# A change to a kernel

A Trainium2 kernel in raw Bass. Each change is traced through the code before it is run; then its result is given, and at the end why.

## The inputs

From the reference program:

~~~python
kernel_name = 'mk_gnn_preln_d1_gnn_r64_351d08'
_drawn_inputs = setup_inputs
def setup_inputs(seed: int=0):
    np.random.seed(seed)
    _w = jnp.asarray
    def _rec_inputs():
        import jax
        import jax.numpy as jnp
        _gk = jax.random.key(seed)
        x = -0.0001006 + 1 * jax.random.normal(jax.random.fold_in(_gk, 1), (100000, 96), jnp.float32)
        src = jax.random.randint(jax.random.fold_in(_gk, 2), (25000,), 0, 100000, jnp.int32)
        dst = jax.random.randint(jax.random.fold_in(_gk, 3), (25000,), 0, 100000, jnp.int32)
        _o = jnp.argsort(dst, stable=True)
        src = src[_o]
        dst = dst[_o]
        edge_attr_64 = 0.000189758 + 1.00013 * jax.random.normal(jax.random.fold_in(_gk, 11), (25000, 64), jnp.float32)
        return (x, src, dst, edge_attr_64)
    x, src, dst, edge_attr_64 = _rec_inputs()
    def _L0_gnn_setup():
        import jax, jax.numpy as jnp
        import numpy as np
        N, E = (50000, 12500)
        NODE_DIM, EDGE_DIM = (96, 64)
        IN_DIM = 2 * NODE_DIM + EDGE_DIM
        key = jax.random.key(seed)
        k = jax.random.split(key, 7)
        h = jax.random.normal(k[0], (N, NODE_DIM), dtype=jnp.float32)
        edge_index = jax.random.randint(k[1], (2, E), 0, N, dtype=jnp.int64)
        edge_attr = jax.random.normal(k[2], (E, EDGE_DIM), dtype=jnp.float32)
        s = 1.0 / np.sqrt(IN_DIM)
        W_e = jax.random.uniform(k[3], (IN_DIM, NODE_DIM), jnp.float32, -s, s)
        b_e = jax.random.uniform(k[4], (NODE_DIM,), jnp.float32, -s, s)
        W_n = jax.random.uniform(k[5], (IN_DIM, NODE_DIM), jnp.float32, -s, s)
        b_n = jax.random.uniform(k[6], (NODE_DIM,), jnp.float32, -s, s)
        return {'h': h, 'edge_index': edge_index, 'edge_attr': edge_attr, 'W_e': W_e, 'b_e': b_e, 'W_n': W_n, 'b_n': b_n}
    _L0_gnn_all = _L0_gnn_setup()
    _L0_gnn_in = {k: v for k, v in _L0_gnn_all.items() if k in ('W_e', 'b_e', 'W_n', 'b_n')}
    del _L0_gnn_all
    return {'x': x, 'src': src, 'dst': dst, 'edge_attr_64': edge_attr_64, 'L0_gnn_W_e': _L0_gnn_in['W_e'], 'L0_gnn_b_e': _L0_gnn_in['b_e'], 'L0_gnn_W_n': _L0_gnn_in['W_n'], 'L0_gnn_b_n': _L0_gnn_in['b_n']}
def setup_inputs(seed=0):
    import zlib
    import numpy as np
    out = dict(_drawn_inputs(seed))
    spreads = {}
    factors = {'L0_gnn_b_e': 28.764, 'L0_gnn_b_n': 21.866}
    for name, (base, spread) in spreads.items():
        noise = np.random.default_rng([zlib.crc32(name.encode()), seed]).standard_normal(out[name].shape)
        drawn = base * np.exp(spread * noise) if base else spread * noise
        out[name] = jnp.asarray(drawn.astype(out[name].dtype))
    for name, factor in factors.items():
        out[name] = (out[name] * factor).astype(out[name].dtype)
    return out
~~~

## The kernel

This version passes the check below. Parts that the changes do not touch are left out, as marked.

~~~python
import concourse.bass as bass
from concourse import mybir
from contextlib import ExitStack
FP32 = mybir.dt.float32
I32 = mybir.dt.int32
ALU = mybir.AluOpType
ACT = mybir.ActivationFunctionType
AX = mybir.AxisListType
P = 128
NODES, D = 100000, 96
EDGES, DE = 25000, 64
IN = 2 * D + DE
TILES = -(-EDGES // P)
TB = 4
STEPS = TILES // TB
LAST_EDGES = EDGES - (TILES - 1) * P
# ... lines 17 to 24 stand in the diff
SLACK = AHEAD * CHUNK - (TB - 1) * (CHUNK // TB)
assert STEPS * TB == TILES and OUTER * NS + 1 == STEPS and STEPS * CHUNK >= NODES > (STEPS - 1) * CHUNK
def build(nc, x, src, dst, edge_attr, w_e, b_e, w_n, b_n, out, count_table):
    ctx = ExitStack()
    with ctx:
        def sb(name, shape, dt=FP32):
            return ctx.enter_context(nc.sbuf_tensor(name, shape, dt))
        def pb(name, shape):
            return ctx.enter_context(nc.psum_tensor(name, shape, FP32))
        def sem(name):
            return ctx.enter_context(nc.semaphore(name))
        def sems(name):
            return [sem(f"{name}{u}") for u in range(NS)]
        ident = sb("ident", [P, P])
        ones = sb("ones", [P, P])
        later = sb("later", [P, P])
        weights = sb("weights", [P, 2, 2 * D])
        bias = sb("bias", [1, 2 * D])
# ... lines 43 to 52 left out
        violations = sb("violations", [P, 1])
        skip = sb("skip", [P, 1])
        flag = sb("flag", [P, 1], I32)
        dst_col = sb("dst_col", [P, 1 + TILES])
        next_col = sb("next_col", [P, TILES])
        gather_f = sb("gather_f", [P, TILES + (NS - 1) * TB, 2])
        scatter_f = sb("scatter_f", [P, TILES])
        gather_idx = [sb(f"gather_idx{u}", [P, TB, 2], I32) for u in range(NS)]
        scatter_idx = [sb(f"scatter_idx{u}", [P, TB], I32) for u in range(NS)]
        node_x = [sb(f"node_x{u}", [P, R, D]) for u in range(NS)]
        node_out = [sb(f"node_out{u}", [P, R, D]) for u in range(NS)]
# ... lines 64 to 70 stand in the diff
        stats = sb("stats", [P, ROWS, 6])
        half_diff = sb("half_diff", [P, ROWS])
        mean2 = [sb(f"mean2_{u}", [P, ROWS]) for u in range(NS)]
        sq_sum = sb("sq_sum", [P, ROWS])
        diff_sq = sb("diff_sq", [P, ROWS])
        var96 = sb("var96", [P, ROWS])
        log_var = sb("log_var", [P, ROWS])
        rough = sb("rough", [P, ROWS])
# ... lines 79 to 98 stand in the diff
        r_mask = sb("r_mask", [P, 1])
        r_count = sb("r_count", [P, 1])
        r_count_new = sb("r_count_new", [P, 1])
        r_inv = sb("r_inv", [P, 1])
# ... lines 103 to 118 stand in the diff
        s_prep = sem("s_prep")
        s_cols = sem("s_cols")
        s_cols_out = sem("s_cols_out")
        s_viol = sem("s_viol")
        s_viol_ps = sem("s_viol_ps")
        s_flag = sem("s_flag")
        s_ones = sem("s_ones")
        node_loaded = sems("node_loaded")
        edge_loaded = sems("edge_loaded")
        across_loaded = sems("across_loaded")
        gathered = sems("gathered")
        node_stored = sems("node_stored")
        scattered = sems("scattered")
        gather_idx_ready = sem("gather_idx_ready")
        stats_done = sem("stats_done")
        parts_done = sem("parts_done")
        diff_sq_done = sem("diff_sq_done")
        var_done = sem("var_done")
        log_var_done = sem("log_var_done")
        rough_done = sem("rough_done")
        newton1_done = sem("newton1_done")
        newton2_done = sem("newton2_done")
# ... lines 141 to 158 stand in the diff
        sum_done = sem("sum_done")
        count_done = sem("count_done")
        inv_done = sem("inv_done")
        final_done = sem("final_done")
        pool_go = sem("pool_go")
        r_zeroed = sem("r_zeroed")
        r_written = sem("r_written")
        r_diag_done = sem("r_diag_done")
        r_across_done = sem("r_across_done")
        r_same_done = sem("r_same_done")
        r_later_done = sem("r_later_done")
        r_sum_done = sem("r_sum_done")
# ... lines 171 to 177 left out
        def steps(eng, step, tail, peeled=1):
            for i in range(NS * peeled):
                step(i, i // NS, i % NS)
            with eng.Fori(peeled, OUTER) as o:
                for u in range(NS):
                    step(o * NS + u, o, u)
            for i in range(STEPS - 1, STEPS + tail):
                step(i, i // NS, i % NS)
        def back(i, o, u, n):
            return i - n, o - (1 if n % NS > u else 0) - n // NS, (u - n) % NS
        def runs_step(i):
            return not isinstance(i, int) or 0 <= i < STEPS
        def wait(eng, semaphore, value):
            if not isinstance(value, int) or value > 0:
                eng.wait_ge(semaphore, value)
        def chunk_of(t, i):
            if isinstance(i, int):
                first = min(i * CHUNK, NODES - CHUNK)
                return t[first:first + CHUNK, :].rearrange("(p r) d -> p r d", p=P)
            v = t[0:(STEPS - 1) * CHUNK, :].rearrange("(c p r) d -> c p r d", p=P, r=R)
            return v[bass.ds(i, 1), :, :, :].rearrange("a p r d -> (a p) r d")
        WHOLE = (STEPS - 1) * TB * P
        @block.sync
        def _(sp):
            sp.wait_ge(s_pad, 1)
            half = P * P
            full = (TILES - 1) * P
            for n, (t, shift_by) in enumerate(((dst, 0), (dst, 1), (src, 0))):
                sp.dma_start(index_rows[:, n, 0, :], t[shift_by:shift_by + half].rearrange("(t e) -> t e", e=P)).then_inc(s_load, 16)
                sp.dma_start(index_rows[0:TILES - 1 - P, n, 1, :],
                             t[half + shift_by:full + shift_by].rearrange("(t e) -> t e", e=P)).then_inc(s_load, 16)
                k = LAST_EDGES - shift_by
                sp.dma_start(index_rows[TILES - 1 - P:TILES - P, n, 1, 0:k],
                             t[full + shift_by:EDGES].rearrange("(a e) -> a e", a=1)).then_inc(s_load, 16)
            def step(i, o, u):
                j, oj, uj = back(i, o, u, NS)
                if runs_step(j):
                    wait(sp, node_sum_done, j + 1)
                    if isinstance(j, int) and j == STEPS - 1:
                        sp.wait_ge(node_stored[(j - 1) % NS], 16 * ((j - 1) // NS + 1))
                    sp.dma_start(chunk_of(out, j), node_out[uj][:, :, :]).then_inc(node_stored[uj], 16)
                if runs_step(i):
                    sp.dma_start(node_x[u][:, :, :], chunk_of(x, i)).then_inc(node_loaded[u], 16)
                    wait(sp, trans_done[1], i - NS + 1)
                    wait(sp, same_done, i - NS + 1)
                    if isinstance(i, int) and i == STEPS - 1:
                        t0, m = WHOLE, (TB - 1) * P
                        sp.dma_start(concat[u][:, 0:TB - 1, 2 * D:IN],
                                     edge_attr[t0:t0 + m, :].rearrange("(t p) f -> p t f", p=P)).then_inc(edge_loaded[u], 16)
                        sp.dma_start(concat[u][0:LAST_EDGES, TB - 1, 2 * D:IN],
                                     edge_attr[t0 + m:EDGES, :]).then_inc(edge_loaded[u], 16)
                        a = dst_across[u][:, :, :].rearrange("p t e -> p (t e)")
                        sp.dma_start(a[:, 0:EDGES - t0], dst[t0:EDGES].partition_broadcast(P)).then_inc(across_loaded[u], 16)
                    else:
                        ev = edge_attr[0:WHOLE, :].rearrange("(b t p) f -> b p t f", t=TB, p=P)
                        dv = dst[0:WHOLE].rearrange("(b e) -> b e", e=TB * P)
                        if isinstance(i, int):
# ... lines 235 to 238 left out
                        sp.dma_start(concat[u][:, :, 2 * D:IN], e_src).then_inc(edge_loaded[u], 16)
                        sp.dma_start(dst_across[u][:, :, :].rearrange("p t e -> p (t e)"),
                                     d_src.partition_broadcast(P)).then_inc(across_loaded[u], 16)
            steps(sp, step, NS)
            for u in range(NS):
                sp.wait_ge(node_stored[u], 16 * ((STEPS - 1 - u) // NS + 1))
        @block.gpsimd
        def _(pool):
            nc.gpsimd.memset(ident[:, :], 0.0).then_inc(s_const, 1)
            nc.gpsimd.memset(ones[:, :], 1.0).then_inc(s_const, 1)
            for b in range(2):
                nc.gpsimd.iota(limit_i[:, b:b + 1], pattern=[[0, 1]], base=(CHUNK // TB) * P * b + SLACK,
                               channel_multiplier=CHUNK // TB).then_inc(s_const, 1)
            pool.wait_ge(s_const, 4)
            nc.gpsimd.affine_select(out=ident[:, :], in_=ident[:, :], compare_op=ALU.not_equal, fill=1.0, base=0,
                                    pattern=[[-1, P]], channel_multiplier=1).then_inc(s_const, 1)
            nc.gpsimd.affine_select(out=later[:, :], in_=ones[:, :], compare_op=ALU.is_gt, fill=0.0, base=0,
                                    pattern=[[-1, P]], channel_multiplier=1).then_inc(s_const, 1)
            def step(i, o, u):
                if runs_step(i):
                    wait(pool, gather_idx_ready, i + 1)
                    wait(pool, base_done, i - NS + 1)
                    pool.sem_inc(pool_go, 1)
                    for t in range(TB):
                        for side in range(2):
                            nc.gpsimd.indirect_dma_start(
# ... lines 265 to 275 stand in the diff
                    pool.sem_inc(pool_go, 1)
                    for t in range(TB):
                        nc.gpsimd.indirect_dma_start(
# ... lines 279 to 292 stand in the diff
                    nc.gpsimd.indirect_dma_start(out=r_count[:, :], out_offset=None, in_=count_table,
                                                 in_offset=bass.IndirectOffsetOnAxis(ap=r_gather[:, :], axis=0)
                                                 ).then_inc(r_gathered, 16)
                    pool.wait_ge(r_new_done, t + 1)
                    pool.sem_inc(pool_go, 1)
                    nc.gpsimd.indirect_dma_start(out=count_table, in_=r_count_new[:, :], in_offset=None,
                                                 out_offset=bass.IndirectOffsetOnAxis(ap=r_scatter[:, :], axis=0),
                                                 bounds_check=NODES - 1, oob_is_err=False).then_inc(r_written, 16)
                    pool.wait_ge(r_written, t * 16 + 32)
                with pool.Fori(0, TILES) as t:
                    pool.wait_ge(r_idx_done, t + TILES + 1)
                    pool.sem_inc(pool_go, 1)
                    nc.gpsimd.indirect_dma_start(out=r_count[:, :], out_offset=None, in_=count_table,
# ... lines 306 to 309 left out
                                                 ).then_inc(r_gathered, 16)
                    pool.wait_ge(r_new_done, t + TILES + 1)
                    pool.sem_inc(pool_go, 1)
                    nc.gpsimd.indirect_dma_start(out=out, in_=r_row_new[:, :], in_offset=None,
                                                 out_offset=bass.IndirectOffsetOnAxis(ap=r_scatter[:, :], axis=0),
                                                 bounds_check=NODES - 1, oob_is_err=False).then_inc(r_written, 16)
                    pool.wait_ge(r_written, t * 16 + 16 * TILES + 32)
        @block.scalar
        def _(act):
            for n, w in enumerate((w_e, w_n)):
# ... lines 320 to 365 stand in the diff
            nc.vector.memset(index_rows[:, 2, :, :], 0).then_inc(s_pad, 1)
            nc.vector.memset(dst_col[:, 0:1], -1.0).then_inc(s_pad, 1)
            nc.vector.memset(gather_f[:, TILES:, :], 0.0)
            nc.vector.memset(messages[:, :, D:D + 1], 1.0).then_inc(s_ones, 1)
            dve.wait_ge(s_load, 16 * 13)
            dve.wait_ge(s_const, 6)
            chain = [0]
            def link(ins):
                chain[0] += 1
                ins.then_inc(s_prep, 1)
                dve.wait_ge(s_prep, chain[0])
            nc.vector.tensor_copy(limit[:, :], limit_i[:, :])
            link(nc.vector.tensor_copy(index_rows_f[:, :, :, :], index_rows[:, :, :, :]))
            dst_r, next_r = index_rows_f[:, 0, :, :], index_rows_f[:, 1, :, :]
            nc.vector.tensor_tensor(broken[:, :, :], dst_r, next_r, ALU.is_gt)
            link(nc.vector.tensor_scalar(real[:, :, :], dst_r, PAD, None, ALU.is_lt))
            for b in range(2):
                last = nc.vector.scalar_tensor_tensor(out=ahead[:, b, :], in0=dst_r[:, b, :], scalar=limit[:, b:b + 1],
                                                      in1=real[:, b, :], op0=ALU.is_ge, op1=ALU.mult)
            link(nc.vector.tensor_tensor(runs[:, :], dst_r[:, :, 0], dst_r[:, :, P - 1], ALU.is_equal))
            link(nc.vector.tensor_tensor(broken[:, :, :], broken[:, :, :], ahead[:, :, :], ALU.add))
            link(nc.vector.tensor_tensor(runs[:, :], runs[:, :], real[:, :, 0], ALU.mult))
            nc.vector.tensor_reduce(broken_sum[:, :], broken[:, :, :], AX.XY, ALU.add)
            link(nc.vector.tensor_reduce(runs_sum[:, :], runs[:, :], AX.X, ALU.add))
            nc.vector.tensor_tensor(violations[:, :], broken_sum[:, :], runs_sum[:, :], ALU.add).then_inc(s_viol, 1)
            cols = cols_ps[:, :, :].rearrange("p b e -> p (b e)")
            dve.wait_ge(s_cols, 1)
            nc.vector.tensor_copy(dst_col[:, 1:1 + TILES], cols[:, 0:TILES]).then_inc(s_cols_out, 1)
            dve.wait_ge(s_cols_out, 1)
            nc.vector.tensor_scalar(gather_f[:, 0:TILES, 1], dst_col[:, 1:1 + TILES], float(NODES - 1), None, ALU.min)
            dve.wait_ge(s_cols, 2)
            nc.vector.tensor_tensor(next_col[:, :], dst_col[:, 1:1 + TILES], cols[:, 0:TILES], ALU.is_equal).then_inc(s_cols_out, 1)
            dve.wait_ge(s_cols, 3)
            link(nc.vector.tensor_copy(gather_f[:, 0:TILES, 0], cols[:, 0:TILES]))
            dve.wait_ge(s_viol_ps, 1)
            link(nc.vector.tensor_scalar(skip[:, :], r_ps[:, 0:1], 0.5, None, ALU.is_gt))
            nc.vector.tensor_copy(flag[:, :], skip[:, :]).then_inc(s_flag, 1)
            link(nc.vector.tensor_scalar(next_col[:, :], next_col[:, :], skip[:, 0:1], PAD, ALU.max, ALU.mult))
            link(nc.vector.tensor_tensor(scatter_f[:, :], next_col[:, :], dst_col[:, 1:1 + TILES], ALU.add))
            def gather_columns(i, u):
                cols4 = bass.ds(i * TB, TB) if not isinstance(i, int) else slice(i * TB, (i + 1) * TB)
                nc.vector.tensor_copy(gather_idx[u][:, :, :], gather_f[:, cols4, :]).then_inc(gather_idx_ready, 1)
            for u in range(NS):
                gather_columns(u, u)
            def tiles_of(i, first=0):
                if isinstance(i, int):
# ... lines 412 to 417 stand in the diff
                    if not isinstance(n, int) or n < STEPS:
                        gather_columns(n, u)
                    for r in range(2 * TB):
                        nc.vector.bn_stats(stats[:, r, :], edge_x[u][:, r // 2, r % 2, :])
                    dve.wait_ge(node_loaded[u], o * 16 + 16)
                    for r in range(R):
                        last = nc.vector.bn_stats(stats[:, 2 * TB + r, :], node_x[u][:, r, :])
                    last.then_inc(stats_done, 1)
                    wait(dve, stats_done, i + 1)
                    nc.vector.tensor_tensor(half_diff[:, :], stats[:, :, 1], stats[:, :, 4], ALU.subtract).then_inc(parts_done, 1)
                    nc.vector.scalar_tensor_tensor(out=sq_sum[:, :], in0=stats[:, :, 2], scalar=D * EPS, in1=stats[:, :, 5],
                                                   op0=ALU.add, op1=ALU.add).then_inc(parts_done, 1)
                    nc.vector.tensor_tensor(mean2[u][:, :], stats[:, :, 1], stats[:, :, 4], ALU.add).then_inc(parts_done, 1)
                    wait(dve, parts_done, i * 3 + 3)
                    nc.vector.tensor_tensor(diff_sq[:, :], half_diff[:, :], half_diff[:, :], ALU.mult).then_inc(diff_sq_done, 1)
# ... lines 433 to 498 stand in the diff
                dve.wait_ge(r_mask_done, n * 2 + 2)
# ... lines 500 to 506 stand in the diff
                    nc.vector.tensor_tensor(r_count_new[:, :], r_count[:, :], r_ps[:, D:D + 1], ALU.add).then_inc(r_new_done, 1)
                with dve.Fori(0, TILES) as t:
                    tile_indices(t, t + TILES)
                    dve.wait_ge(r_gathered, t * 32 + 16 * TILES + 32)
                    nc.vector.tensor_scalar(r_count_new[:, :], r_count[:, :], 1.0, None, ALU.max).then_inc(r_clamped, 1)
                    dve.wait_ge(r_clamped, t + 1)
                    nc.vector.reciprocal(r_inv[:, :], r_count_new[:, :]).then_inc(r_inv_done, 1)
                    dve.wait_ge(r_inv_done, t + 1)
                    nc.vector.scalar_tensor_tensor(out=r_row_new[:, :], in0=r_ps[:, 0:D], scalar=r_inv[:, 0:1], in1=r_row[:, :],
                                                   op0=ALU.mult, op1=ALU.add).then_inc(r_new_done, 1)
        @block.tensor
        def _(pe):
            pe.wait_ge(s_const, 6)
            pe.wait_ge(s_prep, 1)
            for n, row in enumerate((0, 1, 2)):
                if n:
                    pe.wait_ge(s_cols_out, n)
                nc.tensor.transpose(cols_ps[:, 0, :], index_rows_f[:, row, 0, :], ident[:, :])
                k = TILES - P
                nc.tensor.transpose(cols_ps[:, 1, 0:k], index_rows_f[0:k, row, 1, :], ident[0:k, 0:k]).then_inc(s_cols, 1)
            pe.wait_ge(s_viol, 1)
            nc.tensor.matmul(r_ps[:, 0:1], ones[:, :], violations[:, :], start=True, stop=True).then_inc(s_viol_ps, 1)
# ... lines 529 to 557 stand in the diff
                    wait(pe, final_done, j)
                    for t in range(TB):
                        if isinstance(j, int):
                            cur, prev = messages[:, j * TB + t, :], messages[:, max(j * TB + t - 1, 0), :]
                        else:
                            cur = messages[:, bass.ds(j * TB + t, 1), :].rearrange("p a c -> p (a c)")
                            prev = messages[:, bass.ds(j * TB + (t - 1), 1), :].rearrange("p a c -> p (a c)")
# ... lines 565 to 580 stand in the diff
                with pe.Fori(0, TILES) as t:
                    tile_sums(t, t + TILES)
_INS = ["x", "src", "dst", "edge_attr_64", "L0_gnn_W_e", "L0_gnn_b_e", "L0_gnn_W_n", "L0_gnn_b_n"]
def kernel(**inputs):
    import numpy as _np
    import concourse.bacc as _bacc
    from concourse import mybir as _mybir
    from concourse.bass_utils import run_bass_kernel_spmd as _run
    nc = _bacc.Bacc("TRN2", target_bir_lowering=False, num_devices=1)
    arrays, args = {}, []
# ... lines 591 to 594 left out
    out = nc.dram_tensor("out", (NODES, D), FP32, kind="ExternalOutput").ap()
    count_table = nc.dram_tensor("count_table", (NODES, 1), FP32, kind="Internal").ap()
    build(nc, *args, out, count_table)
    return _run(nc, [arrays], core_ids=[0]).results[0]["out"]
~~~

## The check

Each version is built for the chip and then run in the instruction-level simulator with its race detector on. The run must end, and the outputs must be finite and agree with the reference within bounds. A version can fail by a data race, a semaphore race, a deadlock, NaN or inf, wrong values, a read of memory that it has not written, or a refusal by the build. The simulator fills memory that was never written with NaN and refuses most reads of bytes that still belong to an earlier tile. The race detector takes semaphore waits and drains, with what follows from them, as order. Queue order serves between TensorE's matmuls and transposes, except in the row-tile case below; on another engine it does not order a compute instruction's write after an earlier compute instruction's read, whatever the distance. It also counts as data races, when nothing orders them, two engines on one PSUM bank and 32-partition quadrant, reads included; two matmuls from different row tiles of one tiling mode into one bank and quadrant; and two Pool instructions in which different Q7 cores both read or both write the same 16 partitions, the cores being counted from each operand's start partition. A wait on an engine's compute instruction covers its earlier compute instructions. Most reads of SBUF or PSUM bytes last written under another tensor's name are refused, padding included.

## Change 1, to the kernel above

~~~diff
--- before.py
+++ after.py
@@ -17,8 +17,9 @@
 R = 16
 CHUNK = P * R
 ROWS = 2 * TB + R
-NS = 3
+NS = 4
 OUTER = (STEPS - 1) // NS
+BY_DVE = 5
 PAD = float(1 << 20)
 AHEAD = 2
 EPS = 1e-5
@@ -64,7 +65,7 @@
         edge_x = [sb(f"edge_x{u}", [P, TB, 2, D]) for u in range(NS)]
         concat = [sb(f"concat{u}", [P, TB, IN]) for u in range(NS)]
         dst_across = [sb(f"dst_across{u}", [P, TB, P], I32) for u in range(NS)]
-        base = [sb(f"base{u}", [P, TB, D]) for u in range(NS)]
+        base = [sb(f"base{u}", [P, TB, D]) for u in range(2)]
         final = [sb(f"final{u}", [P, TB, D]) for u in range(NS)]
         rstd = [sb(f"rstd{u}", [P, ROWS]) for u in range(NS)]
         shift = [sb(f"shift{u}", [P, ROWS]) for u in range(NS)]
@@ -79,20 +80,19 @@
         rough_sq = sb("rough_sq", [P, ROWS])
         correction = sb("correction", [P, ROWS])
         concat_t = sb("concat_t", [P, 2, 2, 2, P])
-        relu_n = sb("relu_n", [P, TB, D])
-        exp_both = sb("exp_both", [P, TB, 2 * D])
-        log_n = sb("log_n", [P, TB, D])
-        gate_den = sb("gate_den", [P, TB, D])
+        magnitude = sb("magnitude", [P, TB, 2 * D])
+        log1p = sb("log1p", [P, TB, 2 * D])
+        log_gate = sb("log_gate", [P, TB, D])
         gate = sb("gate", [P, TB, D])
         softplus = sb("softplus", [P, TB, D])
         same = sb("same", [P, 2, TB, P])
         count = sb("count", [P, TB])
         inv_count = sb("inv_count", [P, TB])
         messages = sb("messages", [P, TILES, D + 1])
-        zeros = sb("zeros", [80, NODES // 80])
-        diag = sb("diag", [P, P])
-        r_same = sb("r_same", [P, P])
-        r_later = sb("r_later", [P, P])
+        zeros = node_x[0][0:80, :, :].rearrange("p r d -> p (r d)")[:, 0:NODES // 80]
+        diag = same[:, 0, 0, :]
+        r_same = same[:, 0, 1, :]
+        r_later = same[:, 0, 2, :]
         r_gather = sb("r_gather", [P, 1], I32)
         r_scatter = sb("r_scatter", [P, 1], I32)
         r_gather_f = sb("r_gather_f", [P, 1])
@@ -103,16 +103,11 @@
         r_row = sb("r_row", [P, D])
         r_row_new = sb("r_row_new", [P, D])
         trans_ps = [pb(f"trans_ps{h}", [P, 2, 2, P]) for h in range(2)]
-        z_ps = pb("z_ps", [P, 2, 512])
+        z_ps = [pb(f"z_ps{v}", [P, TB, 256]) for v in range(2)]
         sum_ps = pb("sum_ps", [P, TB, D + 1])
-        cols_ps = pb("cols_ps", [P, 2, P])
-        r_ps = pb("r_ps", [P, 2 * P])
-        z_v = [z_ps[:, b, 0:2 * 2 * D].rearrange("p (j c) -> p j c", j=2) for b in range(2)]
-        z_all = z_ps[:, :, 0:4 * D].rearrange("p b (j c) -> p b j c", j=2)
-        def z4(a, b):
-            return z_all[:, :, :, a:b]
-        def as4(ap):
-            return ap.rearrange("p (b j) c -> p b j c", b=2)
+        side_ps = pb("side_ps", [P, 512])
+        cols_ps = side_ps[:, 0:2 * P].rearrange("p (b e) -> p b e", b=2)
+        r_ps = side_ps[:, 2 * P:4 * P]
         s_const = sem("s_const")
         s_load = sem("s_load")
         s_pad = sem("s_pad")
@@ -141,18 +136,18 @@
         rstd_done = sem("rstd_done")
         shift_done = sem("shift_done")
         edge_norm_done = sem("edge_norm_done")
+        dve_norm_done = sem("dve_norm_done")
         node_norm_done = sem("node_norm_done")
         base_done = sem("base_done")
         node_sum_done = sem("node_sum_done")
         trans_done = [sem(f"trans_done{h}") for h in range(2)]
         trans_out = [sem(f"trans_out{h}") for h in range(2)]
         z_done = sem("z_done")
-        relu_done = sem("relu_done")
-        abs_done = sem("abs_done")
-        exp_done = sem("exp_done")
-        log_done = sem("log_done")
+        magnitude_done = sem("magnitude_done")
+        decay_done = sem("decay_done")
+        log1p_done = sem("log1p_done")
+        log_gate_done = sem("log_gate_done")
         softplus_done = sem("softplus_done")
-        gate_den_done = sem("gate_den_done")
         gate_done = sem("gate_done")
         message_done = sem("message_done")
         same_done = sem("same_done")
@@ -265,11 +260,11 @@
                                 out=edge_x[u][:, t, side, :], out_offset=None, in_=x,
                                 in_offset=bass.IndirectOffsetOnAxis(ap=gather_idx[u][:, t, side:side + 1], axis=0),
                             ).then_inc(gathered[u], 16)
-                lag = NS + AHEAD
+                lag = NS + 2
                 j, oj, uj = back(i, o, u, lag)
                 if runs_step(j):
                     wait(pool, final_done, j + 1)
-                    for n in range(NS):
+                    for n in range(AHEAD + 1 if isinstance(j, int) and j == 0 else 1):
                         c, oc, uc = back(i, o, u, lag - AHEAD + n)
                         if runs_step(c):
                             pool.wait_ge(node_stored[uc], oc * 16 + 16)
@@ -279,14 +274,14 @@
                             out=out, in_=final[uj][:, t, :], in_offset=None,
                             out_offset=bass.IndirectOffsetOnAxis(ap=scatter_idx[uj][:, t:t + 1], axis=0),
                             bounds_check=NODES - 1, oob_is_err=False).then_inc(scattered[uj], 16)
-            steps(pool, step, NS + AHEAD, peeled=2)
+            steps(pool, step, NS + 2, peeled=2)
             for u in range(NS):
                 pool.wait_ge(scattered[u], 16 * TB * ((STEPS - 1 - u) // NS + 1))
             pool.wait_ge(s_flag, 1)
             bad = pool.value_load(flag[0:1, 0:1], min_val=0, max_val=1)
             with pool.If(bad != 0):
                 pool.wait_ge(r_zeroed, 1)
-                pool.dma_start(count_table.rearrange("(p n) a -> p (n a)", p=80), zeros[:, :]).then_inc(r_written, 16)
+                pool.dma_start(count_table.rearrange("(p n) a -> p (n a)", p=80), zeros).then_inc(r_written, 16)
                 with pool.Fori(0, TILES) as t:
                     pool.wait_ge(r_idx_done, t + 1)
                     pool.sem_inc(pool_go, 1)
@@ -320,46 +315,53 @@
                 act.dma_start(weights[:, :, n * D:(n + 1) * D], w.rearrange("(b p) d -> p b d", p=P)).then_inc(s_load, 16)
             for n, b in enumerate((b_e, b_n)):
                 act.dma_start(bias[:, n * D:(n + 1) * D], b.rearrange("(a d) -> a d", a=1)).then_inc(s_load, 16)
-            def norm_nodes(i, o, u, lo, hi):
-                last = None
+            nc.scalar.preload_act_table_set("natural_log_exp_and_others")
+            def norm_nodes(u, lo, hi):
                 for r in range(lo, hi):
                     c = 2 * TB + r
                     last = nc.scalar.activation(node_out[u][:, r, :], node_x[u][:, r, :], ACT.Relu,
                                                 bias=shift[u][:, c:c + 1], scale=rstd[u][:, c:c + 1])
                 return last
             def step(i, o, u):
+                j, oj, uj = back(i, o, u, 2)
+                if runs_step(j):
+                    wait(act, z_done, j + 1)
+                    wait(act, log1p_done, j)
+                    nc.scalar.activation(magnitude[:, :, :], z_ps[uj % 2][:, :, 0:2 * D], ACT.Abs).then_inc(magnitude_done, 1)
+                    wait(act, magnitude_done, j + 1)
+                    nc.scalar.activation(magnitude[:, :, :], magnitude[:, :, :], ACT.Exp, scale=-1.0).then_inc(decay_done, 1)
+                    wait(act, decay_done, j + 1)
+                    wait(act, softplus_done, j)
+                    nc.scalar.activation(log1p[:, :, :], magnitude[:, :, :], ACT.Ln, bias=1.0).then_inc(log1p_done, 1)
+                k, ok, uk = back(i, o, u, 1)
+                if runs_step(k):
+                    wait(act, shift_done, k + 1)
+                    wait(act, trans_done[1], k - NS + 1)
+                    wait(act, base_done, k - NS + 1)
+                    for t in range(TB):
+                        for side in range(2):
+                            c = 2 * t + side
+                            last = nc.scalar.activation(concat[uk][:, t, side * D:(side + 1) * D], edge_x[uk][:, t, side, :],
+                                                        ACT.Relu, bias=shift[uk][:, c:c + 1], scale=rstd[uk][:, c:c + 1])
+                    last.then_inc(edge_norm_done, 1)
+                    wait(act, node_stored[uk], ok * 16)
+                    norm_nodes(uk, 0, 4)
+                if runs_step(j):
+                    wait(act, log_gate_done, j + 1)
+                    wait(act, message_done, j)
+                    nc.scalar.activation(gate[:, :, :], log_gate[:, :, :], ACT.Exp).then_inc(gate_done, 1)
+                if runs_step(k):
+                    for h in range(2):
+                        wait(act, trans_done[h], k + 1)
+                        wait(act, z_done, k)
+                        nc.scalar.activation(concat_t[:, h, :, :, :], trans_ps[h][:, :, :, :], ACT.Copy).then_inc(trans_out[h], 1)
+                    norm_nodes(uk, 4, R - BY_DVE).then_inc(node_norm_done, 1)
                 if runs_step(i):
                     wait(act, var_done, i + 1)
                     nc.scalar.activation(log_var[:, :], var96[:, :], ACT.Ln, scale=1.0 / D).then_inc(log_var_done, 1)
                     wait(act, log_var_done, i + 1)
                     nc.scalar.activation(rough[:, :], log_var[:, :], ACT.Exp, scale=-0.5).then_inc(rough_done, 1)
-                j, oj, uj = back(i, o, u, 1)
-                if runs_step(j):
-                    wait(act, z_done, j + 1)
-                    wait(act, softplus_done, j)
-                    nc.scalar.activation(as4(relu_n[:, :, :]), z4(D, 2 * D), ACT.Relu).then_inc(relu_done, 1)
-                    nc.scalar.activation(z4(D, 2 * D), z4(D, 2 * D), ACT.Abs).then_inc(abs_done, 1)
-                    wait(act, abs_done, j + 1)
-                    wait(act, gate_den_done, j)
-                    nc.scalar.activation(as4(exp_both[:, :, :]), z4(0, 2 * D), ACT.Exp, scale=-1.0).then_inc(exp_done, 1)
-                    wait(act, exp_done, j + 1)
-                    nc.scalar.activation(log_n[:, :, :], exp_both[:, :, D:2 * D], ACT.Ln, bias=1.0).then_inc(log_done, 1)
-                if runs_step(i):
-                    wait(act, shift_done, i + 1)
-                    wait(act, trans_done[1], i - NS + 1)
-                    for t in range(TB):
-                        for side in range(2):
-                            c = 2 * t + side
-                            last = nc.scalar.activation(concat[u][:, t, side * D:(side + 1) * D], edge_x[u][:, t, side, :],
-                                                        ACT.Relu, bias=shift[u][:, c:c + 1], scale=rstd[u][:, c:c + 1])
-                    last.then_inc(edge_norm_done, 1)
-                    wait(act, node_stored[u], o * 16)
-                    norm_nodes(i, o, u, 0, R // 2)
-                    for h in range(2):
-                        wait(act, trans_done[h], i + 1)
-                        nc.scalar.activation(concat_t[:, h, :, :, :], trans_ps[h][:, :, :, :], ACT.Copy).then_inc(trans_out[h], 1)
-                    norm_nodes(i, o, u, R // 2, R).then_inc(node_norm_done, 1)
-            steps(act, step, 1)
+            steps(act, step, 2, peeled=2)
         @block.vector
         def _(dve):
             nc.vector.memset(index_rows[:, 0:2, :, :], int(PAD))
@@ -412,6 +414,46 @@
                     return slice(i * TB + first, i * TB + first + TB)
                 return bass.ds(i * TB + first, TB)
             def step(i, o, u):
+                k, ok, uk = back(i, o, u, 1)
+                j, oj, uj = back(i, o, u, 2)
+                if runs_step(k):
+                    wait(dve, rough_done, k + 1)
+                    nc.vector.tensor_tensor(rough_sq[:, :], rough[:, :], rough[:, :], ALU.mult).then_inc(newton1_done, 1)
+                    wait(dve, newton1_done, k + 1)
+                    nc.vector.scalar_tensor_tensor(out=correction[:, :], in0=rough_sq[:, :], scalar=-0.5 / D, in1=var96[:, :],
+                                                   op0=ALU.mult, op1=ALU.mult).then_inc(newton2_done, 1)
+                    wait(dve, newton2_done, k + 1)
+                    wait(dve, node_norm_done, k - NS + 1)
+                    nc.vector.scalar_tensor_tensor(out=rstd[uk][:, :], in0=correction[:, :], scalar=1.5, in1=rough[:, :],
+                                                   op0=ALU.add, op1=ALU.mult).then_inc(rstd_done, 1)
+                    wait(dve, rstd_done, k + 1)
+                    nc.vector.scalar_tensor_tensor(out=shift[uk][:, :], in0=mean2[uk][:, :], scalar=-0.5, in1=rstd[uk][:, :],
+                                                   op0=ALU.mult, op1=ALU.mult).then_inc(shift_done, 1)
+                if runs_step(j):
+                    wait(dve, edge_norm_done, j + 1)
+                    nc.vector.tensor_tensor(base[uj % 2][:, :, :], edge_x[uj][:, :, 1, :], concat[uj][:, :, D:2 * D],
+                                            ALU.add).then_inc(base_done, 1)
+                    wait(dve, node_norm_done, j + 1)
+                    wait(dve, dve_norm_done, j + 1)
+                    nc.vector.scalar_tensor_tensor(out=node_out[uj][:, :, :], in0=node_out[uj][:, :, :], scalar=0.0,
+                                                   in1=node_x[uj][:, :, :], op0=ALU.max, op1=ALU.add).then_inc(node_sum_done, 1)
+                if runs_step(k):
+                    wait(dve, shift_done, k + 1)
+                    wait(dve, node_stored[uk], ok * 16)
+                    for r in range(R - BY_DVE, R):
+                        c = 2 * TB + r
+                        last = nc.vector.tensor_scalar(node_out[uk][:, r, :], node_x[uk][:, r, :], rstd[uk][:, c:c + 1],
+                                                       shift[uk][:, c:c + 1], ALU.mult, ALU.add)
+                    last.then_inc(dve_norm_done, 1)
+                if runs_step(j):
+                    wait(dve, log1p_done, j + 1)
+                    wait(dve, gate_done, j)
+                    nc.vector.scalar_tensor_tensor(out=log_gate[:, :, :], in0=z_ps[uj % 2][:, :, 0:D], scalar=0.0,
+                                                   in1=log1p[:, :, 0:D], op0=ALU.min, op1=ALU.subtract
+                                                   ).then_inc(log_gate_done, 1)
+                    nc.vector.scalar_tensor_tensor(out=softplus[:, :, :], in0=z_ps[uj % 2][:, :, D:2 * D], scalar=0.0,
+                                                   in1=log1p[:, :, D:2 * D], op0=ALU.max, op1=ALU.add
+                                                   ).then_inc(softplus_done, 1)
                 if runs_step(i):
                     dve.wait_ge(gathered[u], o * (16 * 2 * TB) + 16 * 2 * TB)
                     n = i + NS
@@ -433,66 +475,40 @@
                     wait(dve, diff_sq_done, i + 1)
                     nc.vector.scalar_tensor_tensor(out=var96[:, :], in0=diff_sq[:, :], scalar=D / 4.0, in1=sq_sum[:, :],
                                                    op0=ALU.mult, op1=ALU.add).then_inc(var_done, 1)
-                j, oj, uj = back(i, o, u, 2)
-                if runs_step(j):
-                    wait(dve, sum_done, j + 1)
+                m, om, um = back(i, o, u, 3)
+                if runs_step(m):
+                    wait(dve, sum_done, m + 1)
                     nc.vector.tensor_scalar(count[:, :], sum_ps[:, :, D], 1.0, None, ALU.max).then_inc(count_done, 1)
-                    wait(dve, count_done, j + 1)
+                    wait(dve, count_done, m + 1)
                     nc.vector.reciprocal(inv_count[:, :], count[:, :]).then_inc(inv_done, 1)
-                    wait(dve, scattered[uj], oj * (16 * TB))
-                    nc.vector.tensor_copy(scatter_idx[uj][:, :], scatter_f[:, tiles_of(j)])
-                    wait(dve, inv_done, j + 1)
+                    wait(dve, scattered[um], om * (16 * TB))
+                    nc.vector.tensor_copy(scatter_idx[um][:, :], scatter_f[:, tiles_of(m)])
+                    wait(dve, inv_done, m + 1)
                     for t in range(TB):
-                        last = nc.vector.scalar_tensor_tensor(out=final[uj][:, t, :], in0=sum_ps[:, t, 0:D],
-                                                              scalar=inv_count[:, t:t + 1], in1=base[uj][:, t, :],
+                        last = nc.vector.scalar_tensor_tensor(out=final[um][:, t, :], in0=sum_ps[:, t, 0:D],
+                                                              scalar=inv_count[:, t:t + 1], in1=base[um % 2][:, t, :],
                                                               op0=ALU.mult, op1=ALU.add)
                     last.then_inc(final_done, 1)
-                j, oj, uj = back(i, o, u, 1)
-                if runs_step(j):
-                    rounds = oj + 1
-                    wait(dve, across_loaded[uj], rounds * 16)
+                if runs_step(j):
+                    wait(dve, across_loaded[uj], oj * 16 + 16)
                     for prev in range(2):
-                        k = dst_col[:, tiles_of(j, 1 - prev)].unsqueeze(2).to_broadcast([P, TB, P])
-                        last = nc.vector.tensor_tensor(same[:, prev, :, :], dst_across[uj][:, :, :], k, ALU.is_equal)
+                        col = dst_col[:, tiles_of(j, 1 - prev)].unsqueeze(2).to_broadcast([P, TB, P])
+                        last = nc.vector.tensor_tensor(same[:, prev, :, :], dst_across[uj][:, :, :], col, ALU.is_equal)
                     last.then_inc(same_done, 1)
-                if runs_step(i):
-                    wait(dve, rough_done, i + 1)
-                    nc.vector.tensor_tensor(rough_sq[:, :], rough[:, :], rough[:, :], ALU.mult).then_inc(newton1_done, 1)
-                    wait(dve, newton1_done, i + 1)
-                    nc.vector.scalar_tensor_tensor(out=correction[:, :], in0=rough_sq[:, :], scalar=-0.5 / D, in1=var96[:, :],
-                                                   op0=ALU.mult, op1=ALU.mult).then_inc(newton2_done, 1)
-                    wait(dve, newton2_done, i + 1)
-                    nc.vector.scalar_tensor_tensor(out=rstd[u][:, :], in0=correction[:, :], scalar=1.5, in1=rough[:, :],
-                                                   op0=ALU.add, op1=ALU.mult).then_inc(rstd_done, 1)
-                    wait(dve, rstd_done, i + 1)
-                    nc.vector.scalar_tensor_tensor(out=shift[u][:, :], in0=mean2[u][:, :], scalar=-0.5, in1=rstd[u][:, :],
-                                                   op0=ALU.mult, op1=ALU.mult).then_inc(shift_done, 1)
-                if runs_step(j):
-                    wait(dve, edge_norm_done, j + 1)
-                    nc.vector.tensor_tensor(base[uj][:, :, :], edge_x[uj][:, :, 1, :], concat[uj][:, :, D:2 * D],
-                                            ALU.add).then_inc(base_done, 1)
-                    wait(dve, node_norm_done, j + 1)
-                    nc.vector.tensor_tensor(node_out[uj][:, :, :], node_out[uj][:, :, :], node_x[uj][:, :, :],
-                                            ALU.add).then_inc(node_sum_done, 1)
-                    wait(dve, exp_done, j + 1)
-                    nc.vector.tensor_scalar(gate_den[:, :, :], exp_both[:, :, 0:D], 1.0, None, ALU.add).then_inc(gate_den_done, 1)
-                    wait(dve, gate_den_done, j + 1)
-                    nc.vector.reciprocal(gate[:, :, :], gate_den[:, :, :]).then_inc(gate_done, 1)
-                    wait(dve, log_done, j + 1)
-                    nc.vector.tensor_tensor(softplus[:, :, :], relu_n[:, :, :], log_n[:, :, :], ALU.add).then_inc(softplus_done, 1)
+                    wait(dve, gate_done, j + 1)
                     wait(dve, softplus_done, j + 1)
                     nc.vector.tensor_tensor(messages[:, tiles_of(j), 0:D], gate[:, :, :], softplus[:, :, :],
                                             ALU.mult).then_inc(message_done, 1)
-            steps(dve, step, 2, peeled=2)
+            steps(dve, step, 3, peeled=2)
             bad = dve.value_load(flag[0:1, 0:1], min_val=0, max_val=1)
             def tile_indices(t, n):
                 dst_t = dst_col[:, bass.ds(t + 1, 1)]
                 dve.wait_ge(r_written, n * 16 + 16)
-                nc.vector.tensor_scalar(diag[:, :], ident[:, :], dst_t, None, ALU.mult).then_inc(r_diag_done, 1)
+                nc.vector.tensor_scalar(diag, ident[:, :], dst_t, None, ALU.mult).then_inc(r_diag_done, 1)
                 dve.wait_ge(r_across_done, n + 1)
-                nc.vector.tensor_scalar(r_same[:, :], r_ps[:, P:2 * P], dst_t, None, ALU.is_equal).then_inc(r_same_done, 1)
+                nc.vector.tensor_scalar(r_same, r_ps[:, P:2 * P], dst_t, None, ALU.is_equal).then_inc(r_same_done, 1)
                 dve.wait_ge(r_same_done, n + 1)
-                nc.vector.tensor_tensor(r_later[:, :], r_same[:, :], later[:, :], ALU.mult).then_inc(r_later_done, 1)
+                nc.vector.tensor_tensor(r_later, r_same, later[:, :], ALU.mult).then_inc(r_later_done, 1)
                 dve.wait_ge(r_sum_done, n + 1)
                 nc.vector.tensor_scalar(r_mask[:, :], r_ps[:, D + 1:D + 2], 0.5, PAD, ALU.is_gt, ALU.mult).then_inc(r_mask_done, 1)
                 nc.vector.tensor_scalar(r_gather_f[:, :], dst_t, float(NODES - 1), None, ALU.min).then_inc(r_mask_done, 1)
@@ -500,7 +516,7 @@
                 nc.vector.tensor_copy(r_gather[:, :], r_gather_f[:, :])
                 nc.vector.tensor_tensor(r_scatter[:, :], r_mask[:, :], dst_t, ALU.add).then_inc(r_idx_done, 1)
             with dve.If(bad != 0):
-                nc.vector.memset(zeros[:, :], 0.0).then_inc(r_zeroed, 1)
+                nc.vector.memset(zeros, 0.0).then_inc(r_zeroed, 1)
                 with dve.Fori(0, TILES) as t:
                     tile_indices(t, t)
                     dve.wait_ge(r_gathered, t * 16 + 16)
@@ -529,29 +545,27 @@
             pe.wait_ge(s_ones, 1)
             pe.wait_ge(s_load, 16 * 13)
             def step(i, o, u):
-                if runs_step(i):
-                    wait(pe, edge_norm_done, i + 1)
-                    if isinstance(i, int) and i == STEPS - 1:
-                        pe.wait_ge(edge_loaded[u], o * 16 + 32)
-                    else:
-                        pe.wait_ge(edge_loaded[u], o * 16 + 16)
+                k, ok, uk = back(i, o, u, 1)
+                if runs_step(k):
+                    wait(pe, edge_norm_done, k + 1)
+                    pe.wait_ge(edge_loaded[uk], ok * 16 + (32 if isinstance(k, int) and k == STEPS - 1 else 16))
                     for h in range(2):
-                        wait(pe, trans_out[h], i)
+                        wait(pe, trans_out[h], k)
                         for t in range(2):
                             for b in range(2):
-                                last = nc.tensor.transpose(trans_ps[h][:, t, b, :], concat[u][:, 2 * h + t, b * P:(b + 1) * P],
+                                last = nc.tensor.transpose(trans_ps[h][:, t, b, :], concat[uk][:, 2 * h + t, b * P:(b + 1) * P],
                                                            ident[:, :])
                         last.then_inc(trans_done[h], 1)
-                    wait(pe, exp_done, i)
+                    wait(pe, softplus_done, k - 1)
                     for h in range(2):
-                        wait(pe, trans_out[h], i + 1)
+                        wait(pe, trans_out[h], k + 1)
                         for t in range(2):
-                            z = z_v[h][:, t, :]
+                            z = z_ps[uk % 2][:, 2 * h + t, 0:2 * D]
                             nc.tensor.matmul(z, ones[0:1, :], bias[0:1, :], start=True, stop=False)
                             for b in range(2):
                                 last = nc.tensor.matmul(z, concat_t[:, h, t, b, :], weights[:, b, :], start=False, stop=(b == 1))
                     last.then_inc(z_done, 1)
-                j, oj, uj = back(i, o, u, 1)
+                j, oj, uj = back(i, o, u, 2)
                 if runs_step(j):
                     wait(pe, message_done, j + 1)
                     wait(pe, same_done, j + 1)
@@ -565,16 +579,16 @@
                         nc.tensor.matmul(sum_ps[:, t, :], same[:, 0, t, :], cur, start=True, stop=False)
                         last = nc.tensor.matmul(sum_ps[:, t, :], same[:, 1, t, :], prev, start=False, stop=True)
                     last.then_inc(sum_done, 1)
-            steps(pe, step, 1)
+            steps(pe, step, 2, peeled=2)
             pe.wait_ge(s_flag, 1)
             bad = pe.value_load(flag[0:1, 0:1], min_val=0, max_val=1)
             def tile_sums(t, n):
                 pe.wait_ge(r_diag_done, n + 1)
-                nc.tensor.matmul(r_ps[:, P:2 * P], ones[:, :], diag[:, :], start=True, stop=True).then_inc(r_across_done, 1)
+                nc.tensor.matmul(r_ps[:, P:2 * P], ones[:, :], diag, start=True, stop=True).then_inc(r_across_done, 1)
                 pe.wait_ge(r_later_done, n + 1)
                 m = messages[:, bass.ds(t, 1), :].rearrange("p a c -> p (a c)")
-                nc.tensor.matmul(r_ps[:, 0:D + 1], r_same[:, :], m, start=True, stop=True)
-                nc.tensor.matmul(r_ps[:, D + 1:D + 2], r_later[:, :], ones[:, 0:1], start=True, stop=True).then_inc(r_sum_done, 1)
+                nc.tensor.matmul(r_ps[:, 0:D + 1], r_same, m, start=True, stop=True)
+                nc.tensor.matmul(r_ps[:, D + 1:D + 2], r_later, ones[:, 0:1], start=True, stop=True).then_inc(r_sum_done, 1)
             with pe.If(bad != 0):
                 with pe.Fori(0, TILES) as t:
                     tile_sums(t, t)
~~~

### Trace

1. Hunks in order.
- `NS` 3 to 4, so `OUTER = 48 // 4 = 12` (STEPS 49, TILES 196); `BY_DVE = 5`.
- `base` shrinks to two slots.
- `relu_n`, `exp_both`, `log_n`, `gate_den` give way to `magnitude`, `log1p`, `log_gate`; `zeros`, `diag`, `r_same`, `r_later` become views of `node_x[0]` and `same`.
- PSUM: `z_ps` becomes two `[P, 4, 256]` tensors; `cols_ps` and `r_ps` share `side_ps`.
- Semaphores renamed; `dve_norm_done` is new.
- Pool: the `node_stored` waits drop to one, three at j = 0.
- ScalarE: new stage lags, table preload, node rows 0 to 10.
- VectorE: lags k = i-1, j = i-2, m = i-3; node rows 11 to 15.
- TensorE: lags k = i-1, j = i-2; `wait(pe, softplus_done, k - 1)`.

2. Loop shape. The assert holds: 12·4+1 = 49. With `peeled=2`, steps 0 to 7 are static and 8 to 47 run in the loop. The pool's lag of 6 gives j ≥ 2 inside it. `uj % 2` equals j mod 2 because NS is even.

3. Space. PSUM: `trans_ps` 2 × 2 KiB, `z_ps` 2 × 4 KiB, `sum_ps` 1552 B, `side_ps` 2 KiB: 2+4+1+1 = 8 banks. SBUF per partition: `messages` 76048; per slot 6144+6144+3072+4096+2048+1536+48+288 = 23376, times four 93504; `base` 3072; `ident`, `ones`, `later` 1536; `weights` 1536; `bias` 768; the column tables about 4030; statistics about 1350; `concat_t` 4096; `magnitude` and `log1p` 6144; three of 1536 = 4608; `same` 4096; `r_row` pair 768. The sum is about 201.6 kB. Lines 43 to 52 are left out; the shapes used imply about 9.2 kB (two of 3072, three of 1024). That gives roughly 210.8 kB, against about 208 KiB usable in the Trainium skill, SBUF — State Buffer. The exact total cannot be formed; it appears to fit narrowly.

4. Do two engines meet in the `side_ps` bank? VectorE's reads of `cols`: the first increments `s_cols_out` to 1, the second to 2, and TensorE's transposes n = 1, 2 wait on those values. The third read, `link(tensor_copy(gather_f[:, 0:TILES, 0], cols...))`, follows `s_cols ≥ 3`. TensorE's next instruction is `matmul(r_ps[:, 0:1], ...)`, behind `pe.wait_ge(s_viol, 1)` only. `s_viol` is incremented by the `violations` add, which VectorE issues before any `cols` read. So the matmul follows transposes n = 2 by queue order, and VectorE's third read follows the same transposes by `s_cols`. Is anything between the two? `dve.wait_ge(s_viol_ps, 1)` stands after the third read, and TensorE never waits on `s_prep` past 1 or `s_cols_out` past 2. Before the change `cols_ps` and `r_ps` were separate tensors. Now `cols_ps` is bytes 0 to 1023 and `r_ps` bytes 1024 to 2047 of one 2 KiB tensor, a single bank. Both accesses cover 128 partitions. The Trainium skill, PSUM — Partial Sum Buffer, states that a TensorE write and a VectorE read in one bank and quadrant collide even at disjoint columns. The pair is unordered on every schedule, in the prologue: a PSUM bank conflict.

5. `z_ps` layout. Slice t starts at byte 1024·t and spans 768 B, so it stays inside a bank. Groups t = 0, 1 share a bank but run one after the other, so the second `start=True` clears bits of a finished group only. Readers take columns 0 to 191, all written.

6. `z_ps` readers. ScalarE's Abs of j precedes `log1p_done` j+1, which VectorE awaits before its two reads; the engines take turns. TensorE rewrites slot k mod 2 after `softplus_done ≥ k-1`, the read of step k-2: for k = 2 the value is 1, step 0. The wait covers the earlier `log_gate` read as well. Closed.

7. Arithmetic. `min(z,0) - log1p(exp(-|z|))` is log sigmoid, and Exp gives the gate. `max(z,0) + log1p` is softplus. `max(node_out, 0) + node_x` supplies the ReLU for rows 11 to 15 and leaves rows 0 to 10 unchanged. Each PSUM-reading op has one PSUM tensor input.

8. `base` with two slots. At step i VectorE writes `base[(i-2)%2]`, last read by `final` of i-4 in step i-1 on the same engine, where queue order does not count. Is there a chain through other engines? TensorE's sum of i-3 (its step i-1) waits `final_done ≥ i-3`, which covers `final` i-4, but VectorE awaits that sum only later in step i. Before the write VectorE has waited `rough_done ≥ i`, `edge_norm_done ≥ i-1` and, in step i-1, its own semaphores. After `final` in step i-1 comes `wait(dve, softplus_done, j+1)`, an earlier instruction. In step i, `wait(dve, newton1_done, k+1)` waits on a VectorE instruction issued after that `final`, and a wait covers earlier instructions. That closes i = 4 through 49. At i = 50, k = 49 does not run, j = 48 writes `base[0]`, last read by `final` 46 in step 49. Waits on later VectorE instructions: none. `edge_norm_done ≥ 49` comes from ScalarE step 49, after `shift_done ≥ 49`, which precedes `final` 46. `gate_done ≥ 48` follows `log_gate` 47, also earlier. No printed line orders this last write, so a second race is likely in the tail.

9. `same`. The write for j sits after `wait(dve, sum_done, m+1)` with m = j-1, so TensorE's earlier read is done.

10. `rough` and `var96`. ScalarE writes `rough` i after `var_done` i+1, which follows VectorE's Newton reads of i-1. VectorE's `var96` write follows `diff_sq_done`, which covers them too.

11. `rstd`, `shift`, `node_out`. `wait(dve, node_norm_done, k - NS + 1)` covers ScalarE's reads of the slot. Both normalising writers of `node_out` wait `node_stored[uk] ≥ ok*16` and touch different rows. `concat_t` is guarded by `wait(act, z_done, k)`, `gate` by `message_done ≥ j`, `log_gate` by `gate_done ≥ j`.

12. Progress. ScalarE step i needs `log_gate` i-2 from VectorE step i, which needs `log1p` i-2 from the head of ScalarE step i, plus `rough` i-1, `edge_norm` i-2 and `node_norm` i-2 from its step i-1. `node_stored` of k-4 comes from sync step k, needing `node_sum` k-4. `scattered` of m-4 comes from pool step m+2 = i-1, needing gather indices issued in VectorE step i-5 and chunk i-5 stored at sync step i-1. No cycle appears.

13. Pool waits. At step i, c = i-4 = j+2; j = 0 waits chunks 2, 1, 0, later j add one chunk each. For j = 47, 48 chunk 48 was awaited at j = 46. Coverage is complete.

14. The aliased fallback views run only when `bad != 0`; sorted `dst` makes that unlikely. The body of `preload_act_table_set` is not printed.

15. Weighing. The bank conflict of step 4 is certain and lies in the prologue, ahead of the tail race on `base[0]` in step 8. A build refusal over SBUF space or the preload call would come earlier but is only possible. The forecast is a data race on the `side_ps` bank.

Verdict before the run: it fails with a data race (chance of passing: 5 in 100).

### Result

The version failed with a data race.

~~~text
PsumBankConflict: PSUM bank conflict (core 0): DVE READ(side_ps) and the earlier PE WRITE(side_ps) both use PSUM bank 7, partitions 0-31, and nothing orders them: the earlier instruction is PE instruction #7 and engine DVE is only synchronized with PE instructions through #6.
Prior Instruction I-2783 :  PE Matmult wait:S[s_viol]>=1 out=[dt.float32@side_ps_set+256:[[512, 128], [1, 1]]] in=[dt.float32@violations_set:[[1, 128], [1, 1]], dt.float32@ones_set:[[128, 128], [1, 128]]] start_tensor_calc=True stop_tensor_calc=True tile_size=(128, 128) tile_position=(0, 0)  update:S[s_viol_ps]++1
Current Instruction I-1493 : DVE TensorCopy wait:S[s_cols]>=3 out=[dt.float32@gather_f_set:[[416, 128], [2, 196]]] in=[dt.float32@side_ps_set:[[512, 128], [1, 196]]]  update:S[s_prep]++1
~~~

## Trying a fix

Step 4 of the trace found this: PE instruction #7, I-2783, is the `violations` matmul; I-1493, the third `cols` read, is the seventh `link` on `s_prep`. Step 8's tail race on `base[0]`, shared by `softplus` at j = 48, is mended too, through `message_done`.

~~~diff
--- before.py
+++ after.py
@@ -431,4 +431,5 @@
                                                    op0=ALU.mult, op1=ALU.mult).then_inc(shift_done, 1)
                 if runs_step(j):
+                    wait(dve, message_done, j)
                     wait(dve, edge_norm_done, j + 1)
                     nc.vector.tensor_tensor(base[uj % 2][:, :, :], edge_x[uj][:, :, 1, :], concat[uj][:, :, D:2 * D],
@@ -542,4 +543,5 @@
                 nc.tensor.transpose(cols_ps[:, 1, 0:k], index_rows_f[0:k, row, 1, :], ident[0:k, 0:k]).then_inc(s_cols, 1)
             pe.wait_ge(s_viol, 1)
+            pe.wait_ge(s_prep, 7)
             nc.tensor.matmul(r_ps[:, 0:1], ones[:, :], violations[:, :], start=True, stop=True).then_inc(s_viol_ps, 1)
             pe.wait_ge(s_ones, 1)
~~~

Six `link` calls precede the third `cols` read, so 7 orders the matmul after it; VectorE waits for `s_viol_ps` only later, so no cycle. At j = 48, `message_done` at 48 covers message 47 and `final` 46 before `base` and `softplus` are rewritten. Every such wait names an earlier VectorE instruction. The remaining risk is another fault that the prologue stop hid, or a miscounted value; both look small. Chance of passing: 84 in 100.

The patched version passed the check.

The run confirms that with both added waits the version passes; it was not run on a chip. The `s_prep` wait cures the reported fault: it orders the pair and gives up only the overlap of the matmul with VectorE's third read. No run tested the `message_done` wait alone, so the tail races on `base[0]` and `softplus` rest on the code. At earlier steps that wait adds no order, because the wait on `newton1_done` just before it already covers both reads.

## Why change 1 failed

Two engines may not use one PSUM bank and quadrant at once, even at disjoint columns; the message and the Trainium skill, PSUM — Partial Sum Buffer, agree. Before change 1 the two lines were just as unordered, and separate PSUM tensors for `cols_ps` and `r_ps` protected them. On a chip an overlap raises `PSUM_COLLISION` and can corrupt the read, here the gather indices; whether the two overlap there was not run.

The trace in hindsight. The forecast before the first run was right. Step 4 decided it and named the pair that the message reports. Step 8 holds as well: in step 50 of change 1 no wait before the `base[0]` write covers `final` 46. The trace missed the like race on `softplus`, which step 11 does not list: the `messages` product of j = 47 reads it at the end of step 49, and nothing awaited before the write in step 50 covers that read. In the patched version `wait(dve, message_done, j)` covers both. The failing run stopped before either tail race, and no run showed one. The results settle two doubts: the SBUF total of step 3, which rested on left-out lines and an inferred 9.2 kB, fits, and `preload_act_table_set` in step 14 builds. The fallback views of step 14 rested on a guess about `bad`.

To carry over. When a change packs two PSUM tensors into one bank, list every access to either view, including those in untouched prologue lines, and check that each pair on different engines in the same quadrant is ordered by semaphore waits or drains, directly or through a chain of them; disjoint columns do not separate them.
